# A change to a kernel

A Trainium2 kernel in raw Bass for eight cores. Each change is traced through the code before it is run; then its result is given, and at the end why.

## The inputs

From the reference program:

~~~python
kernel_name = 'mk_decoder_preln_d1_seqx_r4_030a76'
~~~

The reference program's inputs, by name, type and shape, before any split over the cores:

~~~text
x: float32 [8, 256, 256]
ctx_1024: float32 [8, 77, 256]
L0_attn_Wq: float32 [256, 256]
L0_attn_Wk: float32 [256, 256]
L0_attn_Wv: float32 [256, 256]
L0_attn_Wo: float32 [256, 256]
L0_xattn_Wq: float32 [256, 256]
L0_xattn_bq: float32 [256]
L0_xattn_Wk: float32 [256, 256]
L0_xattn_bk: float32 [256]
L0_xattn_Wv: float32 [256, 256]
L0_xattn_bv: float32 [256]
L0_xattn_Wo: float32 [256, 256]
L0_xattn_bo: float32 [256]
L0_ffn_w1: float32 [1024, 256]
L0_ffn_conv_w: float32 [1024, 1, 3]
L0_ffn_conv_b: float32 [1024]
L0_ffn_w2: float32 [256, 1024]
~~~

## The kernel

This version passes the check below. Parts that the changes do not touch are left out, as marked.

~~~python
from contextlib import ExitStack
import numpy as np
import concourse.bass as bass
from concourse import mybir
ALU = mybir.AluOpType
ACT = mybir.ActivationFunctionType
AX = mybir.AxisListType
F32 = mybir.dt.float32
BF16 = mybir.dt.bfloat16
NCORES = 8
P = 128
T, D = 256, 256
TT = T // P
DK = D // P
NH, HD = 16, 16
NS = 77
FH = 1024
NC = FH // P
ROW = 32
Q_NORM, K_NORM, INV_POS, INV_NEG = HD, HD + 1, HD + 2, HD + 3
DROWS = HD + 4
PAIRS = NH // 2
G = 4
NG = NH // G
GROUPS = TT * NG
CH = G * TT * P
L8 = P // HD
XB = G * NS
EPS = 1e-5
TINY = 1e-16
HUGE = 1e16
RMAX = 1e6
ROUND = 12582912.0
ONE_ROOT = (4, 5, 6, 7)
ACT_RELU = (0, 1)
POOL_SUMS = (0, 1, 2, 3)
IN_B = (1, 3, 5)
CONV_PAIRS = (0, 1)
SILU_ORDER = (0, 2, 3, 1)
POOL_YZ = (1,)
ACT_ZQ = 3
ZQ_ORDER = (0, 2, 3, 1)
TAPS = 3
def layer(nc, x, ctxT, wqk, wv, wo, xwq, xbqk, xwkv, xbv, xwo, xbo, w1, cw, cb, w2, ident_d, parity_d, out):
    with ExitStack() as stack:
        def sb(name, shape, dt=F32):
            return stack.enter_context(nc.sbuf_tensor(name, shape, dt))
        def ps(name, shape):
            return stack.enter_context(nc.psum_tensor(name, shape, F32))
        def sem(name):
            return stack.enter_context(nc.semaphore(name))
# ... lines 52 to 67 left out
        CW, CB = sb("CW", [P, NC, 3]), sb("CB", [P, NC])
        wsum, wmean, wrec = sb("wsum", [P, 2, 2]), sb("wmean", [P, 2]), sb("wrec", [P, 2])
        X = sb("X", [P, TT, D])
        XN = sb("XN", [P, TT, D])
        XNT = sb("XNT", [P, DK, T])
        NRM = sb("NRM", [P, TT, 2, NH])
        ONE_N, NOT0, INV = (sb(s, [P, TT, 2, NH]) for s in ("ONE_N", "NOT0", "INV"))
        OTHER = sb("OTHER", [P, 2, TT, NH])
        E = sb("E", [P, 3, TT, NH, ROW])
        QKT = sb("QKT", [P, NG, 2, T])
        INVT = sb("INVT", [P, NG, T])
        V = sb("V", [P, TT, NH, ROW])
        U = sb("U", [P, GROUPS, CH])
        S = sb("S", [P, GROUPS, CH])
        R1 = sb("R1", [P, GROUPS - len(ONE_ROOT), CH])
        SQ = R1[:, 0, :].rearrange("p (t s h d) -> p t s h d", t=TT, s=2, d=HD)
        OT = sb("OT", [P, TT, NG * P])
        RZ = sb("RZ", [P, TT, NH])
        Z = sb("Z", [P, TT, D])
        ZT = sb("ZT", [P, TT, DK, P])
        CT = sb("CT", [P, DK, NS])
        KX = sb("KX", [P, DK, 2, NS])
        VX = sb("VX", [NS, NH, ROW])
        X1B = sb("X1B", [P, TT, D])
        EXNT = sb("EXNT", [P, TT, DK, P])
        QX = sb("QX", [P, TT, DK, P])
        MX = sb("MX", [P, TT, NH])
        def late(first, n, form="p c -> p c", **sizes):
            place = E[:, :, :, :, :].rearrange("p s t h r -> p (s t h r)")
            return place[:, first:first + n].rearrange(form, **sizes)
        PX = R1[:, :, :].rearrange("p m c -> p (m c)")[:, 0:TT * NH * NS].rearrange("p (t h s) -> p t h s", t=TT, s=NS)
        PXT = sb("PXT", [NS, TT, NH, P])
        OX = late(0, L8 * P, "p (l t) -> p l t", l=L8)
        RX = sb("RX", [P, 2, 4, G])
        ZX = late(L8 * P, G * P, "p (j l d) -> p j l d", j=G, l=L8)
        ZXT = sb("ZXT", [P, DK, T])
        X2 = sb("X2", [P, TT, D])
        FXN = sb("FXN", [P, TT, D])
        XQT = sb("XQT", [P, DK, T], BF16)
# ... lines 107 to 109 left out
        HC = U[:, 0:3, :].rearrange("p m c -> p (m c)")[:, 0:NC * (T + 2)].rearrange("p (c t) -> p c t", c=NC)
        Y = S[:, 0:2, :].rearrange("p m c -> p (m c)").rearrange("p (c t) -> p c t", c=NC)
        HM = sb("HM", [P, TT, NC // 2])
        YZ = S[:, 2:4, :].rearrange("p m c -> p (m c)").rearrange("p (c t) -> p c t", c=NC)
        ZQ = U[:, 3, :].bitcast(BF16).rearrange("p (c t) -> p c t", c=NC)
        TAP = S[:, NG:NG + 2, :].rearrange("p m c -> p (m c)")[:, 0:TAPS * 2 * len(CONV_PAIRS) * P].rearrange("p (k c f) -> p k c f", k=TAPS, f=P)
        OUT = Z
        pA = ps("pA", [P, 4, 512])
        pB_banks = ps("pB", [P, 4, 512])
        pB = [pB_banks[:, i, :] for i in range(4)]
# ... lines 120 to 140 left out
        pv_full, ot_read, ob_full, rz_made, z_made, zT_full, zT_read, y_full = (
            sem(s) for s in ("pv_full", "ot_read", "ob_full", "rz_made", "z_made", "zT_full", "zT_read", "y_full"))
        x1b_made, exT_full, exT_read, qx_full, qx_read, sx_full, mx_made, sx_read, px_made = (
            sem(s) for s in ("x1b_made", "exT_full", "exT_read", "qx_full", "qx_read", "sx_full", "mx_made", "sx_read", "px_made"))
        pT_full, xo_full, ox_put, xb_full, rx_made, zx_made, zxT_full, yx_full, x2_made = (
            sem(s) for s in ("pT_full", "xo_full", "ox_put", "xb_full", "rx_made", "zx_made", "zxT_full", "yx_full", "x2_made"))
        am_made, iv_made, f_rounded, xq_full, xq_read, sr_full, sr_read = (
            sem(s) for s in ("am_made", "iv_made", "f_rounded", "xq_full", "xq_read", "sr_full", "sr_read"))
# ... lines 149 to 153 left out
        def y_bank(tt):
            return (pA[:, 0, 0:D], pB[1][:, 0:D])[tt]
        sources = (lambda tt: X[:, tt, :], y_bank, lambda tt: pA[:, tt, 0:D])
        for s, src, dst in zip("BEF", sources, (XN, XN, FXN)):
            norms[s] = dict(src=src, dst=dst, st=sb(s + "st", [P, TT, 6]), mv=sb(s + "mv", [P, TT, 2]),
                            ve=sb(s + "ve", [P, TT]), rs=sb(s + "rs", [P, TT]), stats=sem(s + "_stats"),
                            moments=sem(s + "_moments"), vareps=sem(s + "_vareps"), rstd=sem(s + "_rstd"), xn=sem(s + "_xn"))
        x_v = x.rearrange("b (t p) d -> p (b t) d", p=P)
        out_v = out.rearrange("b (t p) d -> p (b t) d", p=P)
        def flat(ap):
            return ap.rearrange("p a b -> p (a b)")
        def dve_stats(v, s, tt):
            n = norms[s]
            v.bn_stats(n["st"][:, tt, :], n["src"](tt)).then_inc(n["stats"], 1)
        def dve_variance(v, s, tts):
            n, a, m = norms[s], tts[0], tts[-1] + 1
            v.wait_ge(n["stats"], m)
            for tt in tts:
                v.bn_aggr(n["mv"][:, tt, :], n["st"][:, tt, :]).then_inc(n["moments"], 1)
            v.wait_ge(n["moments"], m)
            v.tensor_scalar(n["ve"][:, a:m], n["mv"][:, a:m, 1], EPS, None, ALU.add).then_inc(n["vareps"], len(tts))
        def dve_moments(v, s, tts):
            for tt in tts:
                dve_stats(v, s, tt)
            dve_variance(v, s, tts)
        def pool_rstd(g, s, tts):
            n, a, m = norms[s], tts[0], tts[-1] + 1
            g.wait_ge(n["vareps"], m)
            g.tensor_tensor(n["rs"][:, a:m], n["ve"][:, a:m], minus_half[:, a:m], ALU.pow).then_inc(n["rstd"], len(tts))
        def dve_normalise(v, s, tt):
            n = norms[s]
            v.wait_ge(n["rstd"], tt + 1)
            v.tensor_scalar(n["dst"][:, tt, :], n["src"](tt), n["mv"][:, tt, 0:1], n["rs"][:, tt:tt + 1],
                            ALU.subtract, ALU.mult).then_inc(n["xn"], 1)
        def pe_transposes(pe, bank, src, tt):
            for k in range(DK):
                last = pe.transpose(bank[:, k * P:(k + 1) * P], src[:, tt, k * P:(k + 1) * P], ident[:, :])
            return last
        def pe_warm(pe, n, bank, src):
            for _ in range(n):
                pe.matmul(bank, src[:, :], src[:, :].unsqueeze(1).broadcast_to([P, 4, P]), start=True, stop=True)
        def pe_xT(pe, tt):
            pe.wait_ge(norms["B"]["xn"], tt + 1)
            pe_transposes(pe, pB[tt], XN, tt).then_inc(xT_full, 1)
        def pe_qk(pe, k):
            pe.wait_ge(wqk_in[k], 16)
            for tt in range(TT):
                pe.wait_ge(xT_read, tt + 1)
                last = pe.matmul(pB[2 + tt][:, :], XNT[:, k, tt * P:(tt + 1) * P], Wqk[:, k, :], start=(k == 0), stop=(k == DK - 1))
                if k == DK - 1:
                    last.then_inc(qk_full, 1)
        def pe_v(pe):
            for tt in range(TT):
                for k in range(DK):
                    last = pe.matmul(pB[0][:, tt * D:(tt + 1) * D], XNT[:, k, tt * P:(tt + 1) * P], Wv[:, k, :], start=(k == 0), stop=(k == DK - 1))
            last.then_inc(v_full, 1)
        CHUNKS = [("QK", 0), ("INV", 0), ("QK", 1), ("QK", 2), ("INV", 1), ("QK", 3)]
        ACT_CHUNKS = (0, 3, 5)
        DVE_CHUNKS = (1, 2, 4)
        def chunk_read(pe, n):
            which = n in DVE_CHUNKS
            pe.wait_ge(eT_read[which], (ACT_CHUNKS, DVE_CHUNKS)[which].index(n) + 1)
        def chunk_bank(n):
            return pB[1 + (n + 1) % 3]
        def pe_eT(pe, n):
# ... lines 219 to 223 left out
            if n >= 3:
                chunk_read(pe, n - 3)
            bank = chunk_bank(n)
            parts = ((1, c), (0, c)) if what == "QK" else ((2, 2 * c), (2, 2 * c + 1))
            for i, (s, heads) in enumerate(parts):
                if n == 0 and s == 0:
                    pe.wait_ge(i_put, 4)
                for tt in range(TT):
                    o = (i * TT + tt) * P
                    last = pe.transpose(bank[:, o:o + P], E[:, s, tt, G * heads:G * (heads + 1), :].rearrange("p h r -> p (h r)"), ident[:, :])
            last.then_inc(eT_full, 1)
        def chunk_put(copy, n):
            what, c = CHUNKS[n]
            dst = QKT[:, c] if what == "QK" else INVT[:, 2 * c:2 * c + 2]
            return copy(dst.rearrange("p s t -> p (s t)"), chunk_bank(n)[:, :]).then_inc(eT_read[n in DVE_CHUNKS], 1)
        def group_banks(m):
            return pB_banks if m in IN_B else pA
        def pe_group(pe, m):
            qh, c = divmod(m, NG)
# ... lines 243 to 253 left out
            for left, first in ((QKT[:, c, 0], 0), (INVT[:, c], T)):
                for kt in range(TT):
                    for i in range(G):
                        rows, o = slice(ROW * i, ROW * i + DROWS), first + kt * P
                        last = pe.matmul(banks[:, i, o:o + P], left[rows, kt * P:(kt + 1) * P], QKT[rows, c, 1, qh * P:(qh + 1) * P], start=True, stop=True)
            last.then_inc(r_full, 1)
        def distances(m):
            return group_banks(m)[:, :, 0:T]
        def inverses(m):
            return group_banks(m)[:, :, T:2 * T]
# ... lines 264 to 272 left out
                for kt in range(TT):
                    last = pe.matmul(pB[0][ROW * i:ROW * (i + 1), g * P:(g + 1) * P], V[:, kt, G * g + i, :], w[:, i, kt, :],
                                     start=(kt == 0), stop=(kt == TT - 1))
            last.then_inc(pv_full, 1)
        def pe_ob(pe, tt):
            pe.wait_ge(ot_read, tt + 1)
            for g in range(NG):
                last = pe.transpose(pB[1 - tt][:, g * P:(g + 1) * P], OT[:, tt, g * P:(g + 1) * P], ident[:, :])
            last.then_inc(ob_full, 1)
        def pe_zT(pe, tt):
            pe.wait_ge(z_made, tt + 1)
            pe.wait_ge(*((w_mean, 1) if tt == 0 else (kv_read, 5)))
            pe_transposes(pe, pB[2 + tt][:, 0:D], Z, tt).then_inc(zT_full, 1)
        def pe_residual(pe, bank, src, tt):
            pe.matmul(bank, ident[:, :], src[:, tt, :], start=True, stop=False)
        def pe_y(pe, tt):
            pe.wait_ge(zT_read, tt + 1)
            for k in range(DK):
                last = pe.matmul(y_bank(tt), ZT[:, tt, k, :], Wo[:, k, :], start=False, stop=(k == DK - 1))
            last.then_inc(y_full, 1)
        def pe_kv(pe):
            pe.wait_ge(ctx_in, 16 * 5)
            pe.wait_ge(u_made, IN_B[-1] + 1)
            for o in range(DK):
                for k in range(DK):
                    pe.matmul(pB[3][:, o * NS:(o + 1) * NS], XWkv[:, k, o * P:(o + 1) * P], CT[:, k, :], start=(k == 0), stop=(k == DK - 1))
            for k in range(DK):
                last = pe.matmul(pB[3][0:NS, D:2 * D], CT[:, k, :], XWkv[:, k, D:2 * D], start=(k == 0), stop=(k == DK - 1))
            last.then_inc(kv_full, 1)
        def pe_wtot(pe):
            pe.wait_ge(w_abs, 4)
            pe.wait_ge(c_set, 4)
            pe.wait_ge(u_made, IN_B[-1] + 1)
            for n in range(2):
                last = pe.matmul(pB[2][:, 0:2], ones[:, :], wsum[:, n, :], start=(n == 0), stop=(n == 1))
            last.then_inc(w_tot, 1)
        def pe_exT(pe, tt):
            pe.wait_ge(norms["E"]["xn"], tt + 1)
            pe_transposes(pe, pB[2 + tt][:, 0:D], XN, tt).then_inc(exT_full, 1)
        def pe_qx(pe, tt):
            pe.wait_ge(exT_read, tt + 1)
            for o in range(DK):
                for k in range(DK):
                    last = pe.matmul(pB[2 + tt][:, D + o * P:D + (o + 1) * P], XWq[:, k, o * P:(o + 1) * P], EXNT[:, tt, k, :], start=(k == 0), stop=(k == DK - 1))
            last.then_inc(qx_full, 1)
        def pe_sx(pe, tt, b):
            pe.wait_ge(qx_read, DK * (tt + 1))
            if tt == 0:
                pe.wait_ge(x1b_made, 1)
                pe.wait_ge(kv_read, 5)
            else:
                pe.wait_ge(pT_read[b % 2], b // 2 + 1)
            rows = slice(ROW * b, ROW * (b + 1))
            for o in range(DK):
                last = pe.matmul(pA[:, b, o * 2 * NS:(o + 1) * 2 * NS], QX[rows, tt, o, :],
                                 KX[rows, o].rearrange("p e s -> p (e s)"), start=True, stop=True)
            last.then_inc(sx_full, 1)
        def pe_pT(pe, tt, b):
            pe.wait_ge(px_made, NG * tt + b + 1)
            for j in range(G):
                last = pe.transpose(pA[0:NS, b, j * P:(j + 1) * P], PX[:, tt, G * b + j, :], ident[:, :])
            last.then_inc(pT_full, 1)
        def pe_xo(pe, tt, b):
            pe.wait_ge(pT_read[b % 2], NG // 2 * tt + b // 2 + 1)
            if b == 0:
                pe.wait_ge(x1b_made, TT)
            if b == 0 and tt == 1:
                pe.wait_ge(ox_put, 2)
            for i in range(G):
                h = 8 * (i // 2) + 2 * b + i % 2
                g, j = divmod(h, G)
                bank = pB[1] if tt == 0 else pB[g // 2]
                last = pe.matmul(bank[ROW * j:ROW * (j + 1), g * P:(g + 1) * P], VX[:, h, :], PXT[:, tt, G * b + i, :], start=True, stop=True)
            last.then_inc(xo_full, 1)
        def pe_xb(pe, i):
            if i == 0:
                pe.wait_ge(ox_put, 6)
            for l in range(4):
                last = pe.transpose(pB[2 + i][:, l * P:(l + 1) * P], OX[:, 4 * i + l, :], ident[:, :])
            last.then_inc(xb_full, 1)
        def pe_zxT(pe):
            pe.wait_ge(zx_made, 2)
            pe.wait_ge(qx_read, DK * TT)
            for j in range(G):
                last = pe.transpose(pB[3 * (j // 2)][:, j % 2 * P:(j % 2 + 1) * P], ZX[:, j].rearrange("p l d -> p (l d)"), ident[:, :])
            last.then_inc(zxT_full, 1)
        def pe_yx(pe, tt):
            for k in range(DK):
                if tt == 0:
                    for read in zxT_read:
                        pe.wait_ge(read, k + 1)
                last = pe.matmul(pA[:, tt, 0:D], ZXT[:, k, tt * P:(tt + 1) * P], XWo[:, k, :], start=False, stop=(k == DK - 1))
            last.then_inc(yx_full, 1)
        def pe_xqT(pe, tt):
            pe.wait_ge(f_rounded, tt + 1)
            pe_transposes(pe, (pB[3], pB[0])[tt][:, 0:D], FXN, tt).then_inc(xq_full, 1)
        def pe_spread(pe, column, bank, full):
            for tt in range(TT):
                last = pe.matmul(bank[:, tt * P:(tt + 1) * P], column[:, tt:tt + 1].broadcast_to([P, P]), ident[:, :], start=True, stop=True)
            last.then_inc(full, 1)
        def pe_srow(pe):
            pe.wait_ge(iv_made, 1)
            pe_spread(pe, iv[:, 0], pB[1], sr_full)
        def pe_zrow(pe):
            pe.wait_ge(z_step, 2)
            pe_spread(pe, rc[:, 1], pB[1], zr_full)
            pe_spread(pe, rc[:, 1], pB[2], zr2_full)
        def pe_h(pe, i):
            if i == 0:
                pe.wait_ge(xq_read, TT)
                pe.wait_ge(w_ready, 1)
                pe.wait_ge(x2_made, TT)
            for c in (2 * i, 2 * i + 1):
                for k in range(DK):
                    last = pe.matmul(pA[:, i, (c % 2) * T:(c % 2 + 1) * T], W1[:, k, c * P:(c + 1) * P], XQT[:, k, :], start=(k == 0), stop=(k == DK - 1))
            last.then_inc(h_full, 1)
        def conv_bank(c):
            return pB[(2, 3, 0, 2)[c]][:, 0:T]
        def pe_conv(pe, c):
            i = c // 2
            pe.wait_ge(h_read, i + 1)
            if c == 3:
                pe.wait_ge(act_made, 1)
            pe.wait_ge(taps_made, TAPS)
            pe.wait_ge(edge_set, 1)
            for k in range(TAPS):
                last = pe.matmul(conv_bank(c), TAP[:, k, 2 * CONV_PAIRS.index(i) + c % 2, :], HC[:, c, k:k + T],
                                 start=(k == 0), stop=(k == TAPS - 1))
            last.then_inc(conv_full, 1)
        def pe_hT(pe, i):
            pe.wait_ge(h_read, i + 1)
            pe.wait_ge(act_made, 2 * SILU_ORDER.index(i) + 2)
            for tt in range(TT):
                for c in range(2):
                    last = pe.transpose(pA[:, i, (tt * 2 + c) * P:(tt * 2 + c + 1) * P], Y[:, 2 * i + c, tt * P:(tt + 1) * P], ident[:, :])
            last.then_inc(hT_full, 1)
        def pe_f(pe):
            pe.wait_ge(w_ready, 2)
            for i in range(NC // 2):
                if ZQ_ORDER[i] == ACT_ZQ:
                    pe.wait_ge(zq_made_a, 1)
                else:
                    pe.wait_ge(zq_made, DVE_ZQ.index(ZQ_ORDER[i]) + 1)
                chunks = (2 * ZQ_ORDER[i], 2 * ZQ_ORDER[i] + 1)
# ... lines 417 to 422 left out
        def dve_sum(v, tt):
            v.wait_ge(qk_sq, tt + 1)
            v.tensor_reduce(NRM[:, tt], SQ[:, tt], AX.X, ALU.add).then_inc(n_sum, 1)
        def qk_heads(tt):
            return pB[2 + tt][:, :].rearrange("p (s h d) -> p s h d", s=2, d=HD)
# ... lines 428 to 444 left out
        def dve_eT(v, n):
            v.wait_ge(eT_full, n + 1)
            chunk_put(v.tensor_copy, n)
        def group_of(place, m):
            return place[:, m, :].rearrange("p (i t) -> p i t", i=G)
        def dve_recip(v, m):
            v.wait_ge(r_full, m + 1)
            v.tensor_scalar(group_of(U, m), inverses(m), RMAX, -2.0, ALU.min, ALU.mult).then_inc(rm_made, 1)
        def dve_u(v, m):
            if m in ACT_RELU:
                v.wait_ge(d_made, ACT_RELU.index(m) + 1)
                v.scalar_tensor_tensor(out=group_of(U, m), in0=inverses(m), scalar=RMAX, in1=group_of(S, m),
                                       op0=ALU.min, op1=ALU.mult).then_inc(u_made, 1)
            else:
                v.wait_ge(rm_made, m - len(ACT_RELU) + 1)
                v.scalar_tensor_tensor(out=group_of(U, m), in0=distances(m), scalar=0.0, in1=group_of(U, m),
                                       op0=ALU.min, op1=ALU.mult).then_inc(u_made, 1)
        def dve_x(v, m):
            v.wait_ge(u_made, m + 1)
            v.scalar_tensor_tensor(out=S[:, m, :], in0=U[:, m, :], scalar=1.0, in1=U[:, m, :], op0=ALU.add, op1=ALU.mult).then_inc(u_x, 1)
        def dve_kv(v):
            v.wait_ge(kv_full, 1)
            for o in range(DK):
                for e in range(2):
                    v.tensor_scalar(KX[:, o, e, :], pB[3][:, o * NS:(o + 1) * NS], bqk[:, 1, o:o + 1], parity[:, e:e + 1], ALU.add, ALU.mult).then_inc(kv_read, 1)
            v.wait_ge(c_set, 3)
            v.tensor_tensor(VX[:, :, 0:HD], pB[3][0:NS, D:2 * D].rearrange("p (h d) -> p h d", d=HD),
                            bv[:, :].rearrange("p (h d) -> p h d", d=HD), ALU.add).then_inc(kv_read, 1)
        def dve_ot(v, tt):
            v.wait_ge(pv_full, NG * (tt + 1))
            v.tensor_copy(OT[:, tt, :], pB[0][:, :]).then_inc(ot_read, 1)
        def dve_z(v, tt):
            v.wait_ge(ob_full, tt + 1)
            o = pB[1 - tt][:, :].rearrange("p (h c) -> p h c", c=ROW)
            v.reciprocal(RZ[:, tt, :], o[:, :, HD]).then_inc(rz_made, 1)
            v.wait_ge(rz_made, tt + 1)
            v.tensor_tensor(Z[:, tt, :].rearrange("p (h d) -> p h d", d=HD), o[:, :, 0:HD],
                            RZ[:, tt, :].unsqueeze(2).broadcast_to([P, NH, HD]), ALU.mult).then_inc(z_made, 1)
        def dve_x1b(v, tt):
            v.wait_ge(late_in, 16 * 6)
            v.tensor_tensor(X1B[:, tt, :], norms["E"]["src"](tt), bo[:, :], ALU.add).then_inc(x1b_made, 1)
        def dve_zT(v, tt):
            v.wait_ge(zT_full, tt + 1)
            v.tensor_copy(flat(ZT[:, tt]), pB[2 + tt][:, 0:D]).then_inc(zT_read, 1)
        def dve_exT(v, tt):
            v.wait_ge(exT_full, tt + 1)
            v.tensor_copy(flat(EXNT[:, tt]), pB[2 + tt][:, 0:D]).then_inc(exT_read, 1)
        def dve_qx(v, tt):
            v.wait_ge(qx_full, tt + 1)
            for o in range(DK):
                v.tensor_scalar(QX[:, tt, o, :], pB[2 + tt][:, D + o * P:D + (o + 1) * P], bqk[:, 0, o:o + 1], None, ALU.add).then_inc(qx_read, 1)
        def dve_max(v, tt, b):
            v.wait_ge(sx_full, NG * tt + b + 1)
            s = pA[:, b, 0:XB].rearrange("p (h s) -> p h s", s=NS)
            v.tensor_reduce(MX[:, tt, G * b:G * (b + 1)], s, AX.X, ALU.max).then_inc(mx_made, 1)
        def dve_less_max(v, tt, b):
            s = pA[:, b, 0:XB].rearrange("p (h s) -> p h s", s=NS)
            v.wait_ge(mx_made, NG * tt + b + 1)
            v.tensor_tensor(PX[:, tt, G * b:G * (b + 1), :], s, MX[:, tt, G * b:G * (b + 1)].unsqueeze(2).broadcast_to([P, G, NS]),
                            ALU.subtract).then_inc(sx_read, 1)
        def dve_softmax(v, tt):
            for b in range(NG):
                dve_max(v, tt, b)
                if b:
                    dve_less_max(v, tt, b - 1)
            dve_less_max(v, tt, NG - 1)
        def dve_pT(v, tt, b):
            v.wait_ge(pT_full, NG * tt + b + 1)
            v.tensor_copy(flat(PXT[:, tt, G * b:G * (b + 1), :]), pA[0:NS, b, :]).then_inc(pT_read[b % 2], 1)
        def dve_zx(v, i):
            v.wait_ge(xb_full, i + 1)
            o = pB[2 + i][:, :].rearrange("p (l j c) -> p l j c", l=4, j=G)
            v.reciprocal(RX[:, i], o[:, :, :, HD]).then_inc(rx_made, 1)
            v.wait_ge(rx_made, i + 1)
            v.tensor_tensor(ZX[:, :, 4 * i:4 * i + 4, :].rearrange("p j l d -> p l j d"), o[:, :, :, 0:HD],
                            RX[:, i].unsqueeze(3).broadcast_to([P, 4, G, HD]), ALU.mult).then_inc(zx_made, 1)
        def dve_zxT(v):
            v.wait_ge(zxT_full, 1)
            zxT_put(v.tensor_copy, 1)
        def dve_centre(v, tt):
            n = norms["F"]
            v.wait_ge(n["moments"], tt + 1)
            v.tensor_scalar(n["dst"][:, tt, :], n["src"](tt), n["mv"][:, tt, 0:1], None, ALU.subtract).then_inc(n["xn"], 1)
        def act_centre(a, tt):
            n = norms["F"]
            a.wait_ge(n["moments"], tt + 1)
            a.activation(n["dst"][:, tt, :], n["src"](tt), ACT.Identity, scale=-1.0, bias=n["mv"][:, tt, 0:1]).then_inc(n["xn"], 1)
        def dve_absmax(v, tt):
            v.wait_ge(norms["F"]["xn"], tt + 1)
            v.tensor_reduce(am[:, 0, tt:tt + 1], FXN[:, tt, :], AX.X, ALU.max, apply_absolute_value=True).then_inc(am_made, 1)
        def dve_centre_x(v, tt):
            n = norms["B"]
            dve_stats(v, "B", tt)
            v.wait_ge(n["stats"], tt + 1)
            v.bn_aggr(n["mv"][:, tt, :], n["st"][:, tt, :]).then_inc(n["moments"], 1)
            v.wait_ge(n["moments"], tt + 1)
            v.tensor_scalar(XN[:, tt, :], X[:, tt, :], n["mv"][:, tt, 0:1], None, ALU.subtract).then_inc(n["xn"], 1)
        def dve_vareps_x(v):
            n = norms["B"]
            v.tensor_scalar(n["ve"][:, :], n["mv"][:, :, 1], EPS, None, ALU.add).then_inc(n["vareps"], TT)
        def dve_largest(v, tt):
            n = norms["F"]
            v.wait_ge(n["rstd"], tt + 1)
            v.wait_ge(am_made, tt + 1)
            v.tensor_scalar(ac[:, 0, tt:tt + 1], am[:, 0, tt:tt + 1], n["rs"][:, tt:tt + 1], 1e-5, ALU.mult, ALU.max).then_inc(f_step[tt], 1)
        def dve_largest_recip(v, tt):
            v.wait_ge(f_step[tt], 1)
            v.reciprocal(rc[:, 0, tt:tt + 1], ac[:, 0, tt:tt + 1]).then_inc(f_step[tt], 1)
        def dve_quant_scale(v, tt):
            v.wait_ge(f_step[tt], 2)
            v.tensor_scalar(sc[:, tt:tt + 1], rc[:, 0, tt:tt + 1], norms["F"]["rs"][:, tt:tt + 1], (127.0, -127.0)[tt], ALU.mult, ALU.mult).then_inc(f_step[tt], 1)
        def dve_quant(v, tt):
            v.wait_ge(f_step[tt], 3)
            v.tensor_scalar(FXN[:, tt, :], FXN[:, tt, :], sc[:, tt:tt + 1], ROUND, ALU.mult, ALU.add).then_inc(f_rounded, 1)
        def dve_unscale(v):
            v.tensor_scalar(iv[:, 0, :], ac[:, 0, :], wmean[:, 0:1], 1.0 / 127.0, ALU.mult, ALU.mult).then_inc(iv_made, 1)
        def dve_edges(v):
            v.wait_ge(pv_full, NG)
            v.memset(HC[:, :, 0:T + 2:T + 1], 0.0).then_inc(edge_set, 1)
        def dve_h(v, i):
            v.wait_ge(h_full, i + 1)
            if i == 0:
                v.wait_ge(sr_read, 1)
            v.tensor_tensor(HC[:, 2 * i:2 * i + 2, 1:T + 1], pA[:, i, :].rearrange("p (c t) -> p c t", c=2),
                            srow[:, :].unsqueeze(1).broadcast_to([P, 2, T]), ALU.mult).then_inc(h_read, 1)
        def dve_taps(v, i):
            v.wait_ge(edge_set, 1)
            for n, c in enumerate((2 * i, 2 * i + 1)):
                v.wait_ge(tap1, 2 * DVE_PAIRS.index(i) + n + 1)
                v.scalar_tensor_tensor(out=Y[:, c, :], in0=HC[:, c, 0:T], scalar=CW[:, c, 0:1], in1=Y[:, c, :], op0=ALU.mult, op1=ALU.add).then_inc(tap0, 1)
            for n, c in enumerate((2 * i, 2 * i + 1)):
                v.wait_ge(tap0, 2 * DVE_PAIRS.index(i) + n + 1)
                v.scalar_tensor_tensor(out=Y[:, c, :], in0=HC[:, c, 2:T + 2], scalar=CW[:, c, 2:3], in1=Y[:, c, :], op0=ALU.mult, op1=ALU.add).then_inc(tap2, 1)
        def dve_hm(v, i):
            v.wait_ge(hT_full, SILU_ORDER.index(i) + 1)
            v.tensor_reduce(HM[:, :, i], pA[:, i, :].rearrange("p (t c) -> p t c", t=TT), AX.X, ALU.max, apply_absolute_value=True).then_inc(hm_step, 1)
        def dve_quant2(v):
            v.wait_ge(hm_step, NC // 2)
            v.tensor_reduce(am[:, 1, :], HM[:, :, :], AX.X, ALU.max).then_inc(hm_made, 1)
            v.wait_ge(hm_made, 1)
            v.tensor_scalar(ac[:, 1, :], am[:, 1, :], 1e-5, 1.0 / 127.0, ALU.max, ALU.mult).then_inc(z_step, 1)
            v.wait_ge(z_step, 1)
            v.reciprocal(rc[:, 1, :], ac[:, 1, :]).then_inc(z_step, 1)
            v.tensor_scalar(iv[:, 1, :], ac[:, 1, :], wmean[:, 1:2], None, ALU.mult).then_inc(z_step, 1)
        def scale_y(e, i, row, done):
            e.tensor_tensor(YZ[:, 2 * i:2 * i + 2, :], Y[:, 2 * i:2 * i + 2, :], row.unsqueeze(1).broadcast_to([P, 2, T]), ALU.mult).then_inc(done, 1)
        def dve_zq(v, i):
            if i in POOL_YZ:
                v.wait_ge(yz_made_p, POOL_YZ.index(i) + 1)
            else:
                v.wait_ge(yz_made, DVE_YZ.index(i) + 1)
            v.tensor_scalar(flat(ZQ[:, 2 * i:2 * i + 2, :]), flat(YZ[:, 2 * i:2 * i + 2, :]), ROUND, ROUND, ALU.add, ALU.subtract).then_inc(zq_made, 1)
        def dve_out(v, tt):
            v.wait_ge(f_full, tt + 1)
            v.wait_ge(x2_made, tt + 1)
            v.wait_ge(z_step, 3)
            v.scalar_tensor_tensor(out=OUT[:, tt, :], in0=(pB[3], pB[0])[tt][:, 0:D], scalar=iv[:, 1, tt:tt + 1],
                                   in1=X2[:, tt, :], op0=ALU.mult, op1=ALU.add).then_inc(o_made, 1)
        def act_wsum(a, i, n):
            a.wait_ge(wst_in[i], 16)
            a.activation(S[:, NG + 2 * i + n, :], Wst[:, i, n * FH:(n + 1) * FH], ACT.Abs, accum_out=wsum[:, n, i:i + 1]).then_inc(w_abs, 1)
        def dve_wsum(v, i, n):
            v.wait_ge(wst_in[i], 16)
            v.tensor_reduce(wsum[:, n, i:i + 1], Wst[:, i, n * FH:(n + 1) * FH], AX.X, ALU.add, apply_absolute_value=True).then_inc(w_abs, 1)
        def dve_wmean(v):
            v.wait_ge(w_tot, 1)
            v.tensor_scalar(wmean[:, :], pB[2][:, 0:2], 1.0 / (D * FH), 1e-5, ALU.mult, ALU.max).then_inc(w_mean, 1)
            v.wait_ge(w_mean, 1)
            v.reciprocal(wrec[:, :], wmean[:, :]).then_inc(w_rec, 1)
        def pool_wround(g, i):
            g.wait_ge(w_rec, 1)
            g.tensor_scalar(Wst[:, i, :], Wst[:, i, :], wrec[:, i:i + 1], ROUND, ALU.mult, ALU.add).then_inc(w_scaled[i], 1)
        def dve_wcut(v, i, n):
            v.wait_ge(w_scaled[i], 1)
            half = Wst[:, i, n * FH:(n + 1) * FH]
            v.tensor_scalar(half, half, ROUND - 1.0, ROUND + 1.0, ALU.max, ALU.min).then_inc(w_cut[i], 1)
        def pool_wput(g, i):
            g.wait_ge(w_cut[i], 2)
            dst = (W1, W2)[i][:, :, :].rearrange("p a b -> p (a b)")
            g.tensor_scalar(dst, Wst[:, i, :], 1.0, -ROUND, ALU.mult, ALU.add).then_inc(w_ready, 1)
        def act_xT(a, tt):
            a.wait_ge(xT_full, tt + 1)
            a.activation(XNT[:, :, tt * P:(tt + 1) * P], pB[tt][:, 0:D].rearrange("p (k t) -> p k t", k=DK), ACT.Copy).then_inc(xT_read, 1)
        def act_sq(a, tt):
            a.wait_ge(qk_full, tt + 1)
            a.wait_ge(norms["B"]["rstd"], TT)
            a.activation(SQ[:, tt], qk_heads(tt), ACT.Square, scale=norms["B"]["rs"][:, tt:tt + 1]).then_inc(qk_sq, 1)
        def act_qk(a, tt):
            a.activation(E[:, 0:2, tt, :, 0:HD], qk_heads(tt), ACT.Identity, scale=norms["B"]["rs"][:, tt:tt + 1]).then_inc(qk_put, 1)
        def act_v(a):
            a.wait_ge(v_full, 1)
            a.wait_ge(c_set, 2)
            for tt in range(TT):
                last = a.activation(V[:, tt, :, 0:HD], pB[0][:, tt * D:(tt + 1) * D].rearrange("p (h d) -> p h d", d=HD), ACT.Identity,
                                    scale=norms["B"]["rs"][:, tt:tt + 1])
            last.then_inc(v_read, 1)
        def act_eT(a, n):
            a.wait_ge(eT_full, n + 1)
            chunk_put(lambda dst, src: a.activation(dst, src, ACT.Copy), n)
        def act_distances(a, m):
            a.wait_ge(r_full, m + 1)
            a.activation(group_of(S, m), distances(m), ACT.Relu, scale=-2.0).then_inc(d_made, 1)
        def act_root(a, m):
            if m in ONE_ROOT:
                a.wait_ge(u_x, ONE_ROOT.index(m) + 1)
                a.activation(S[:, m, :], S[:, m, :], ACT.Sqrt).then_inc(s_made, 1)
            else:
                a.wait_ge(u_made, m + 1)
                a.activation(S[:, m, :], U[:, m, :], ACT.Sqrt)
                a.activation(R1[:, m, :], U[:, m, :], ACT.Sqrt, bias=1.0).then_inc(s_made, 1)
        def act_ln(a, m, n):
            if m in POOL_SUMS:
                a.wait_ge(sum_made, POOL_SUMS.index(m + n - 1) + 1)
            else:
                a.wait_ge(last_sum_made, DVE_SUMS.index(m + n - 1) + 1)
            bias, scale = (1.0, 2.0) if m in ONE_ROOT else (0.0, 1.0)
            a.activation(S[:, m:m + n, :], U[:, m:m + n, :], ACT.Ln, bias=bias, scale=scale).then_inc(ln_made, n)
        def act_weights(a, m, n):
            a.wait_ge(ln_made, m + n)
            a.activation(U[:, m:m + n, :], S[:, m:m + n, :], ACT.Exp, scale=-1.0 if m in ONE_ROOT else -2.0).then_inc(w_made, n)
        def act_px(a, tt, b):
            a.wait_ge(sx_read, NG * tt + b + 1)
            p = PX[:, tt, G * b:G * (b + 1), :].rearrange("p h s -> p (h s)")
            a.activation(p, p, ACT.Exp, scale=HD ** -0.5).then_inc(px_made, 1)
        def act_ot(a, tt):
            a.wait_ge(pv_full, NG * (tt + 1))
            a.activation(OT[:, tt, :], pB[0][:, :], ACT.Copy).then_inc(ot_read, 1)
        def act_pT(a, tt, b):
            a.wait_ge(pT_full, NG * tt + b + 1)
            a.activation(flat(PXT[:, tt, G * b:G * (b + 1), :]), pA[0:NS, b, :], ACT.Copy).then_inc(pT_read[b % 2], 1)
        def xo_put(copy, tt, b, bank, gs):
            dst = OX[:, :, :].rearrange("p l (b g r) -> p b g r l", b=2, g=NG)[:, b, gs, tt * L8:(tt + 1) * L8, :]
            return copy(dst, bank.rearrange("p (g r b l) -> p b g r l", g=NG, b=2, l=L8)[:, b, gs]).then_inc(ox_put, 1)
        def act_xo(a, tt):
            a.wait_ge(xo_full, NG * (tt + 1))
            for b in range(2):
                xo_put(lambda dst, src: a.activation(dst, src, ACT.Copy), tt, b, pB[1 - tt], slice(0, (NG, 2)[tt]))
        def dve_xo(v):
            v.wait_ge(xo_full, NG * TT)
            for b in range(2):
                xo_put(v.tensor_copy, 1, b, pB[1], slice(2, NG))
        def zxT_put(copy, i):
            for k in range(DK):
                dst = ZXT[:, k, :].rearrange("p (g j r) -> p j g r", g=NG, j=G)[:, 2 * i:2 * i + 2]
                src = pB[3 * i][:, 0:2 * P].rearrange("p (j b g r) -> p b j g r", j=2, b=DK, g=NG)[:, k]
                copy(dst, src).then_inc(zxT_read[i], 1)
        def act_zxT(a):
            a.wait_ge(zxT_full, 1)
            zxT_put(lambda dst, src: a.activation(dst, src, ACT.Copy), 0)
        def act_x2(a, tt):
            a.wait_ge(norms["F"]["xn"], tt + 1)
            a.activation(X2[:, tt, :], norms["F"]["src"](tt), ACT.Copy).then_inc(x2_made, 1)
        def act_xqT(a, tt):
            a.wait_ge(xq_full, tt + 1)
            a.activation(XQT[:, :, tt * P:(tt + 1) * P], (pB[3], pB[0])[tt][:, 0:D].rearrange("p (k t) -> p k t", k=DK),
                         ACT.Identity, bias=minus_round[:, :]).then_inc(xq_read, 1)
        def act_row(a, full, bank, row, read):
            a.wait_ge(full, 1)
            a.activation(row[:, :], bank[:, 0:T], ACT.Copy).then_inc(read, 1)
        def act_tap1(a, i):
            a.wait_ge(h_read, i + 1)
            for c in (2 * i, 2 * i + 1):
                a.activation(Y[:, c, :], HC[:, c, 1:T + 1], ACT.Identity, bias=CB[:, c:c + 1], scale=CW[:, c, 1:2]).then_inc(tap1, 1)
        def act_zq(a):
            i = ACT_ZQ
            a.wait_ge(yz_made, DVE_YZ.index(i) + 1)
            a.activation(YZ[:, 2 * i:2 * i + 2, :], YZ[:, 2 * i:2 * i + 2, :], ACT.Identity, bias=plus_round[:, :]).then_inc(yz_rounded, 1)
            a.wait_ge(yz_rounded, 1)
            a.activation(ZQ[:, 2 * i:2 * i + 2, :], YZ[:, 2 * i:2 * i + 2, :], ACT.Identity, bias=minus_round[:, :]).then_inc(zq_made_a, 1)
        def act_silu(a, i):
            if i in CONV_PAIRS:
                for c in (2 * i, 2 * i + 1):
                    a.wait_ge(conv_full, 2 * CONV_PAIRS.index(i) + c % 2 + 1)
                    a.activation(Y[:, c, :], conv_bank(c), ACT.Silu, bias=CB[:, c:c + 1]).then_inc(act_made, 1)
            else:
                a.wait_ge(tap2, 2 * DVE_PAIRS.index(i) + 2)
                y = flat(Y[:, 2 * i:2 * i + 2, :])
                a.activation(y, y, ACT.Silu).then_inc(act_made, 2)
        def add_roots(e, m, made):
            e.wait_ge(s_made, m + 1)
            a, b = (U, S) if m in ONE_ROOT else (S, R1)
            e.tensor_tensor(U[:, m, :], a[:, m, :], b[:, m, :], ALU.add).then_inc(made, 1)
        def pool_taps(g):
            g.wait_ge(w_made, NG + 2)
            g.wait_ge(late_in, 16 * 6)
            n = 2 * len(CONV_PAIRS)
            for k in range(TAPS):
                g.tensor_tensor(TAP[:, k], ident[:, :].unsqueeze(1).broadcast_to([P, n, P]), CW[:, 0:n, k].unsqueeze(2).broadcast_to([P, n, P]), ALU.mult).then_inc(taps_made, 1)
        def out_half(e, tt):
            e.wait_ge(o_made, tt + 1)
            e.dma_start(out_v[:, tt, :], OUT[:, tt, :]).then_inc(out_done, 16)
        block = stack.enter_context(nc.Block())
        DVE_SUMS = [m for m in range(GROUPS) if m not in POOL_SUMS]
        halves = range(TT)
        DVE_PAIRS = [i for i in range(NC // 2) if i not in CONV_PAIRS]
        DVE_YZ = [0, ACT_ZQ, 2]
        DVE_ZQ = [i for i in ZQ_ORDER if i != ACT_ZQ]
        @block.sync
        def _(sp):
            sp.dma_start(X[:, :, :], x_v).then_inc(x_in, 16)
            sp.dma_start(ident[:, :], ident_d).then_inc(id_in, 16)
            for k in range(DK):
                sp.dma_start(Wqk[:, k, :], wqk[k * P:(k + 1) * P, :]).then_inc(wqk_in[k], 16)
            sp.dma_start(Wv[:, :, :], wv.rearrange("(k p) o -> p k o", p=P)).then_inc(wv_in, 16)
            sp.dma_start(Wst[:, 0, :].rearrange("p (k o) -> p k o", k=DK), w1.rearrange("(k p) o -> p k o", p=P)).then_inc(wst_in[0], 16)
            sp.dma_start(Wst[:, 1, :].rearrange("p (k o) -> p k o", k=NC), w2.rearrange("(k p) o -> p k o", p=P)).then_inc(wst_in[1], 16)
            for dst, src in ((CT[:, :, :], ctxT.rearrange("b (k p) s -> p (b k) s", p=P)),
                             (XWkv[:, :, :], xwkv.rearrange("(k p) o -> p k o", p=P)),
                             (bqk[:, :, :], xbqk), (bv[:, :], xbv.partition_broadcast(NS)), (parity[:, :], parity_d)):
                sp.dma_start(dst, src).then_inc(ctx_in, 16)
            for dst, src in ((Wo[:, :, :], wo.rearrange("(k p) o -> p k o", p=P)),
                             (XWq[:, :, :], xwq.rearrange("(k p) o -> p k o", p=P)),
                             (XWo[:, :, :], xwo.rearrange("(k p) o -> p k o", p=P)),
                             (bo[:, :], xbo.partition_broadcast(P)), (CW[:, :, :], cw), (CB[:, :], cb)):
                sp.dma_start(dst, src).then_inc(late_in, 16)
            out_half(sp, 0)
            sp.wait_ge(out_done, 16 * TT)
# ... lines 762 to 767 left out
            g.wait_ge(e_set, 1)
            g.memset(E[:, 1, :, :, INV_POS:DROWS], 0.0).then_inc(e_set, 1)
            pool_rstd(g, "B", (0, 1))
            g.wait_ge(norms["B"]["xn"], TT)
            g.memset(V[:, :, :, HD:ROW], 1.0).then_inc(c_set, 1)
            g.memset(VX[:, :, HD:ROW], 1.0).then_inc(c_set, 1)
            g.memset(ones[:, :], 1.0).then_inc(c_set, 1)
            g.memset(minus_round[:, :], -ROUND).then_inc(c_set, 1)
            g.memset(plus_round[:, :], ROUND).then_inc(c_set, 1)
            g.wait_ge(id_in, 16)
            g.tensor_copy(ident_b[:, :], ident[:, :]).then_inc(id_made, 1)
            for m in POOL_SUMS:
                add_roots(g, m, sum_made)
            pool_rstd(g, "E", (0,))
            g.wait_ge(last_sum_made, len(DVE_SUMS))
            for i in range(2):
                pool_wround(g, i)
            pool_taps(g)
            pool_rstd(g, "E", (1,))
            g.wait_ge(w_cut[1], 2)
            for i in range(2):
                pool_wput(g, i)
            for tt in halves:
                pool_rstd(g, "F", (tt,))
            g.wait_ge(zr_read, 1)
            for i in POOL_YZ:
                scale_y(g, i, zrow[:, :], yz_made_p)
        @block.scalar
        def _(a):
            a.preload_act_table(ACT.Sqrt)
            for tt in halves:
                act_xT(a, tt)
            for tt in halves:
                act_sq(a, tt)
            for tt in halves:
                act_qk(a, tt)
            act_v(a)
            act_eT(a, 0)
            for n in range(2):
                act_wsum(a, 0, n)
            act_distances(a, 0)
            act_eT(a, 3)
            act_eT(a, 5)
            act_wsum(a, 1, 0)
            act_distances(a, 1)
            for m in range(NG):
                act_root(a, m)
            a.preload_act_table_set("natural_log_exp_and_others")
            for m in (0, 2):
                act_ln(a, m, 2)
                act_weights(a, m, 2)
            a.preload_act_table(ACT.Sqrt)
            for m in range(NG, 2 * NG):
                act_root(a, m)
            a.preload_act_table_set("natural_log_exp_and_others")
            act_ln(a, NG, 2)
            act_weights(a, NG, 2)
            act_ln(a, NG + 2, 2)
            for m in (NG + 2, NG + 3):
                act_weights(a, m, 1)
            act_ot(a, 1)
            for bs in ((0, 1), (2, 3)):
                for b in bs:
                    act_px(a, 0, b)
                for b in bs:
                    act_pT(a, 0, b)
            act_xo(a, 0)
            for b in range(NG):
                act_px(a, 1, b)
            for b in range(1, NG, 2):
                act_pT(a, 1, b)
            act_xo(a, 1)
            act_zxT(a)
            a.preload_act_table(ACT.Silu)
            act_x2(a, 0)
            act_centre(a, 1)
            act_x2(a, 1)
            for tt in halves:
                act_xqT(a, tt)
            act_row(a, sr_full, pB[1], srow, sr_read)
            for i in DVE_PAIRS:
                act_tap1(a, i)
            for i in SILU_ORDER:
                act_silu(a, i)
            act_row(a, zr2_full, pB[2], zrow, zr_read)
            act_zq(a)
            out_half(a, 1)
        @block.vector
        def _(v):
            v.wait_ge(x_in, 16)
            for tt in halves:
                dve_centre_x(v, tt)
            dve_vareps_x(v)
            for tt in halves:
                dve_sum(v, tt)
            dve_norms(v)
            dve_eT(v, 1)
            dve_eT(v, 2)
            dve_eT(v, 4)
            dve_u(v, 0)
            dve_wsum(v, 1, 1)
            for m in range(1, GROUPS - 1):
                if m not in ACT_RELU:
                    dve_recip(v, m)
                dve_u(v, m)
            for m in ONE_ROOT[:-1]:
                dve_x(v, m)
            dve_recip(v, GROUPS - 1)
            dve_u(v, GROUPS - 1)
            dve_wmean(v)
            dve_x(v, GROUPS - 1)
            dve_ot(v, 0)
            add_roots(v, NG, last_sum_made)
            add_roots(v, NG + 1, last_sum_made)
            dve_z(v, 0)
            add_roots(v, NG + 2, last_sum_made)
            dve_zT(v, 0)
            add_roots(v, NG + 3, last_sum_made)
            v.wait_ge(y_full, 1)
            dve_moments(v, "E", (0,))
            dve_x1b(v, 0)
            dve_normalise(v, "E", 0)
            dve_exT(v, 0)
            dve_kv(v)
            dve_qx(v, 0)
            dve_max(v, 0, 0)
            dve_max(v, 0, 1)
            dve_z(v, 1)
            dve_less_max(v, 0, 0)
            dve_zT(v, 1)
            dve_less_max(v, 0, 1)
            dve_max(v, 0, 2)
            dve_less_max(v, 0, 2)
            v.wait_ge(y_full, TT)
            dve_moments(v, "E", (1,))
            dve_x1b(v, 1)
            dve_max(v, 0, 3)
            dve_normalise(v, "E", 1)
            dve_less_max(v, 0, 3)
            dve_exT(v, 1)
            for n in range(2):
                dve_wcut(v, 0, n)
            dve_qx(v, 1)
            dve_wcut(v, 1, 0)
            dve_softmax(v, 1)
            dve_wcut(v, 1, 1)
            for b in range(0, NG, 2):
                dve_pT(v, 1, b)
            dve_edges(v)
            dve_xo(v)
            for i in range(2):
                dve_zx(v, i)
            dve_zxT(v)
            v.wait_ge(yx_full, 1)
            dve_stats(v, "F", 0)
            dve_variance(v, "F", (0,))
            dve_centre(v, 0)
            v.wait_ge(yx_full, TT)
            dve_stats(v, "F", 1)
            dve_absmax(v, 0)
            dve_variance(v, "F", (1,))
            dve_largest(v, 0)
            dve_largest_recip(v, 0)
            dve_absmax(v, 1)
            dve_quant_scale(v, 0)
            dve_largest(v, 1)
            dve_quant(v, 0)
            dve_largest_recip(v, 1)
            dve_quant_scale(v, 1)
            dve_quant(v, 1)
            dve_unscale(v)
            for i in range(NC // 2):
                dve_h(v, i)
            for i in DVE_PAIRS:
                dve_taps(v, i)
            for i in SILU_ORDER:
                dve_hm(v, i)
            dve_quant2(v)
            v.wait_ge(zr_full, 1)
            scale_y(v, 0, pB[1][:, 0:T], yz_made)
            dve_zq(v, 0)
            scale_y(v, ACT_ZQ, pB[1][:, 0:T], yz_made)
            scale_y(v, 2, pB[1][:, 0:T], yz_made)
            dve_zq(v, 2)
            dve_zq(v, 1)
            for tt in halves:
                dve_out(v, tt)
        @block.tensor
        def _(pe):
            pe.wait_ge(id_in, 16)
            for tt in halves:
                pe_xT(pe, tt)
            for k in range(DK):
                pe_qk(pe, k)
            pe.wait_ge(wv_in, 16)
            pe_v(pe)
            pe_eT(pe, 0)
            pe_eT(pe, 1)
            pe_group(pe, 0)
            for n in range(2, len(CHUNKS)):
                pe_eT(pe, n)
            for m in range(1, GROUPS):
                pe_group(pe, m)
            pe_wtot(pe)
            for m in range(NG):
                pe_pv(pe, m)
            pe_kv(pe)
            pe_ob(pe, 0)
            pe.wait_ge(u_made, GROUPS)
            pe.wait_ge(late_in, 16 * 6)
            pe_residual(pe, y_bank(0), X, 0)
            pe_zT(pe, 0)
            pe_y(pe, 0)
            pe_residual(pe, y_bank(1), X, 1)
            pe_pv(pe, NG)
            pe_exT(pe, 0)
            pe_pv(pe, NG + 1)
            pe_qx(pe, 0)
            pe_pv(pe, NG + 2)
            pe_pv(pe, NG + 3)
            for b in range(NG):
                pe_sx(pe, 0, b)
            pe_ob(pe, 1)
            pe_zT(pe, 1)
            pe_y(pe, 1)
            for b in range(NG - 1):
                pe_pT(pe, 0, b)
            pe_exT(pe, 1)
            pe_pT(pe, 0, NG - 1)
            for b in (0, 1):
                pe_xo(pe, 0, b)
            pe_qx(pe, 1)
            for b in (2, 3):
                pe_xo(pe, 0, b)
            for b in range(NG):
                pe_sx(pe, 1, b)
            for b in range(NG):
                pe_pT(pe, 1, b)
            for b in range(NG):
                pe_xo(pe, 1, b)
            for i in range(2):
                pe_xb(pe, i)
            pe.wait_ge(x1b_made, TT)
            for read in pT_read:
                pe.wait_ge(read, TT * NG // 2)
            for tt in halves:
                pe_residual(pe, pA[:, tt, 0:D], X1B, tt)
            pe_zxT(pe)
            for tt in halves:
                pe_yx(pe, tt)
            pe_warm(pe, 7, pA[:, 3, :], ident_b)
            pe_xqT(pe, 0)
            pe_xqT(pe, 1)
            pe_srow(pe)
            for i in range(NC // 2):
                pe_h(pe, i)
            for c in range(3):
                pe_conv(pe, c)
            for i in SILU_ORDER[:2]:
                pe_hT(pe, i)
            pe_conv(pe, 3)
            for i in SILU_ORDER[2:]:
                pe_hT(pe, i)
            pe_warm(pe, 3, pB[3][:, :], ident_b)
            pe_zrow(pe)
            pe_warm(pe, 2, pB[3][:, :], ident_b)
            pe_f(pe)
def kernel(**inputs):
    import concourse.bacc as bacc
    from concourse.bass_utils import run_bass_kernel_spmd
    g = {k: np.asarray(v) for k, v in inputs.items()}
    feature = np.arange(P)
    shared = {
        "wqk": np.concatenate([g["L0_attn_Wq"].T, g["L0_attn_Wk"].T], 1),
        "wv": g["L0_attn_Wv"].T,
        "wo": g["L0_attn_Wo"].T,
        "xwq": g["L0_xattn_Wq"],
        "xbqk": np.stack([g["L0_xattn_bq"].reshape(DK, P).T, g["L0_xattn_bk"].reshape(DK, P).T], 1),
        "xwkv": np.concatenate([g["L0_xattn_Wk"], g["L0_xattn_Wv"]], 1),
        "xbv": g["L0_xattn_bv"],
        "xwo": g["L0_xattn_Wo"],
        "xbo": g["L0_xattn_bo"],
        "w1": g["L0_ffn_w1"].T,
        "cw": g["L0_ffn_conv_w"].reshape(NC, P, 3).transpose(1, 0, 2),
        "cb": g["L0_ffn_conv_b"].reshape(NC, P).T,
        "w2": g["L0_ffn_w2"].T,
        "ident": np.eye(P, dtype=np.float32),
        "parity": np.stack([(feature // HD) % 2 == e for e in range(2)], 1).astype(np.float32),
    }
    per_core = []
    for b in range(NCORES):
        mine = {"x": g["x"][b:b + 1], "ctxT": g["ctx_1024"][b:b + 1].transpose(0, 2, 1)} | shared
        per_core.append({f"in_{name}": np.ascontiguousarray(a) for name, a in mine.items()})
    nc = bacc.Bacc("TRN2", target_bir_lowering=False, num_devices=NCORES)
    args = [nc.dram_tensor(name, a.shape, mybir.dt.from_np(a.dtype), kind="ExternalInput").ap() for name, a in per_core[0].items()]
    args.append(nc.dram_tensor("out", (1, T, D), F32, kind="ExternalOutput").ap())
    layer(nc, *args)
    r = run_bass_kernel_spmd(nc, per_core, core_ids=list(range(NCORES)))
    return np.concatenate([r.results[b]["out"] for b in range(NCORES)], 0)
~~~

## The check

Each version is built for the chip and then run in the instruction-level simulator with its race detector on. The run must end, and the outputs must be finite and agree with the reference within bounds. A version can fail by a data race, a semaphore race, a deadlock, NaN or inf, wrong values, a read of memory that it has not written, or a refusal by the build. The simulator fills memory that was never written with NaN and refuses most reads of bytes that still belong to an earlier tile.

## Change 1, to the kernel above

~~~diff
--- before.py
+++ after.py
@@ -336,12 +336,12 @@
             pe.wait_ge(pT_read[b % 2], NG // 2 * tt + b // 2 + 1)
             if b == 0:
                 pe.wait_ge(x1b_made, TT)
-            if b == 0 and tt == 1:
-                pe.wait_ge(ox_put, 2)
+            if b == 0 and tt == 0:
+                pe.wait_ge(qx_read, DK)
             for i in range(G):
                 h = 8 * (i // 2) + 2 * b + i % 2
                 g, j = divmod(h, G)
-                bank = pB[1] if tt == 0 else pB[g // 2]
+                bank = pB[2] if tt == 0 else pB[g // 2]
                 last = pe.matmul(bank[ROW * j:ROW * (j + 1), g * P:(g + 1) * P], VX[:, h, :], PXT[:, tt, G * b + i, :], start=True, stop=True)
             last.then_inc(xo_full, 1)
         def pe_xb(pe, i):
@@ -677,12 +677,12 @@
             return copy(dst, bank.rearrange("p (g r b l) -> p b g r l", g=NG, b=2, l=L8)[:, b, gs]).then_inc(ox_put, 1)
         def act_xo(a, tt):
             a.wait_ge(xo_full, NG * (tt + 1))
-            for b in range(2):
-                xo_put(lambda dst, src: a.activation(dst, src, ACT.Copy), tt, b, pB[1 - tt], slice(0, (NG, 2)[tt]))
-        def dve_xo(v):
-            v.wait_ge(xo_full, NG * TT)
-            for b in range(2):
-                xo_put(v.tensor_copy, 1, b, pB[1], slice(2, NG))
+            for b in range(2)[tt - 1:]:
+                xo_put(lambda dst, src: a.activation(dst, src, ACT.Copy), tt, b, pB[2 - 2 * tt], slice(0, (NG, 2)[tt]))
+        def dve_xo(v, tt):
+            v.wait_ge(xo_full, NG * (tt + 1))
+            for b in range(1 + tt):
+                xo_put(v.tensor_copy, tt, b, pB[2 - tt], slice(2 * tt, NG))
         def zxT_put(copy, i):
             for k in range(DK):
                 dst = ZXT[:, k, :].rearrange("p (g j r) -> p j g r", g=NG, j=G)[:, 2 * i:2 * i + 2]
@@ -831,11 +831,11 @@
                     act_px(a, 0, b)
                 for b in bs:
                     act_pT(a, 0, b)
-            act_xo(a, 0)
             for b in range(NG):
                 act_px(a, 1, b)
             for b in range(1, NG, 2):
                 act_pT(a, 1, b)
+            act_xo(a, 0)
             act_xo(a, 1)
             act_zxT(a)
             a.preload_act_table(ACT.Silu)
@@ -913,8 +913,9 @@
             dve_wcut(v, 1, 1)
             for b in range(0, NG, 2):
                 dve_pT(v, 1, b)
+            dve_xo(v, 0)
             dve_edges(v)
-            dve_xo(v)
+            dve_xo(v, 1)
             for i in range(2):
                 dve_zx(v, i)
             dve_zxT(v)
@@ -990,17 +991,16 @@
             pe_ob(pe, 1)
             pe_zT(pe, 1)
             pe_y(pe, 1)
-            for b in range(NG - 1):
+            for b in (0, 1):
                 pe_pT(pe, 0, b)
             pe_exT(pe, 1)
-            pe_pT(pe, 0, NG - 1)
-            for b in (0, 1):
-                pe_xo(pe, 0, b)
+            pe_pT(pe, 0, 2)
             pe_qx(pe, 1)
-            for b in (2, 3):
-                pe_xo(pe, 0, b)
+            pe_pT(pe, 0, 3)
             for b in range(NG):
                 pe_sx(pe, 1, b)
+            for b in range(NG):
+                pe_xo(pe, 0, b)
             for b in range(NG):
                 pe_pT(pe, 1, b)
             for b in range(NG):
~~~

### Trace

1. Hunks in order.
   - `pe_xo`: the wait `ox_put, 2` (tt=1, b=0) goes. A wait `qx_read, DK` (tt=0, b=0) comes. The tt=0 bank moves from `pB[1]` to `pB[2]`.
   - `act_xo` / `dve_xo`: tt=0 copies are split between ScalarE and VectorE; `dve_xo` gains `tt`.
   - ScalarE: `act_xo(a, 0)` moves behind the tt=1 `act_px` and `act_pT`.
   - VectorE: `dve_xo(v, 0)` added before `dve_edges`; `dve_xo(v, 1)` after it.
   - TensorE: the order is now pT(0,0), pT(0,1), exT(1), pT(0,2), qx(1), pT(0,3), four sx(1), four xo(0), four pT(1), four xo(1).

2. Are the slices right? In `act_xo`, `range(2)[tt - 1:]` is `range(2)[-1:]` for tt=0, so b=1 only. For tt=1 it is `range(2)[0:]`, so b=0 and 1. Its bank `pB[2 - 2 * tt]` gives `pB[2]`, then `pB[0]`. In `dve_xo`, `range(1 + tt)` gives b=0, then b=0 and 1; `pB[2 - tt]` gives `pB[2]`, then `pB[1]`; `slice(2 * tt, NG)` gives g=0..3, then g=2..3. The writer uses `pB[2]` for tt=0 and `pB[g // 2]` for tt=1, so g=0,1 lie in `pB[0]` and g=2,3 in `pB[1]`. Every (tt, b, g) is copied once, from the right bank.

3. Does `ox_put` still reach 6? ScalarE gives 1 and 2, VectorE 1 and 2, which makes 6. The only remaining wait is `pe.wait_ge(ox_put, 6)` in `pe_xb`, which needs all of them, so mixed incrementers cannot satisfy it early.

4. Is `pB[2]` free when xo(0,0) writes it? Earlier contents were zT(0) and exT(0) in columns 0:256 and qx(0) in columns 256:512. Their readers are `dve_zT(0)`, `dve_exT(0)` and the two `dve_qx(0)` instructions. VectorE's last increments are `qx_read` 1 and 2, and `pe.wait_ge(qx_read, DK)` with DK=2 covers them. `dve_wmean` also read it, and `pe_zT(0)` waited on `w_mean`. The following write, xb(0), waits for `ox_put` 6, which includes both copies from `pB[2]`.

5. What did the removed `ox_put, 2` protect? It kept xo(1), writing `pB[1]`, behind the ScalarE copies of xo(0) from `pB[1]`. That data is now in `pB[2]`. Other old occupants of `pB[1]` are ob(0), whose reader `dve_z(0)` finishes before `pe_zT(0)` passes `z_made` 1, and y(1), read by `dve_stats("E")`, `dve_x1b(1)` and `dve_normalise("E", 1)`. The last is not covered by `x1b_made`, but `pe_exT(1)` waits for `norms["E"]["xn"]` 2 and precedes every xo. For `pB[0]`, the reader `dve_z(1)` finishes before `pe_zT(1)` passes `z_made` 2. Nothing is exposed by the removal.

6. Does the new TensorE order deadlock? exT(1) needs E xn 2, which needs y(1) and sx_full 4 for `dve_max(0,3)`; all are issued earlier. pT(0,2) needs `px_made` 3; VectorE's less_max(0,2) precedes the wait for y. qx(1) needs `exT_read` 2; before it VectorE performs `dve_less_max(0,3)`, which needs only sx. pT(0,3) needs `px_made` 4, already on its way. sx(1,b) needs `qx_read` 4 and `pT_read[b % 2]` of 1,1,2,2; ScalarE supplies these from act_pT(0,0..3) without needing xo. xo(0,b) needs the same pT_read counts. pT(1,b) needs `px_made` 5..8, for which ScalarE no longer stops at `act_xo(a, 0)`. xo(1,0) needs `pT_read[0]` 3, from dve_pT(1,0), which stands before `dve_xo(v, 0)`. `xo_full` 4 arrives before pT(1) is even issued. No cycle.

7. Do the OX writes collide? OX is a view of E's first columns; E's readers finished with the eT chunks. VectorE writes b=0 and ScalarE b=1 of the same l range, disjoint elements. PX and PXT keep their old ordering: pT(1,b) overwrites `pA[:, b]` only after `px_made`, behind `sx_read`.

8. Who reads `pB[2]` together? ScalarE: `a.wait_ge(xo_full, NG * (tt + 1))`, i.e. 4, then one activation from `pB[2]`, all 128 partitions. VectorE: the same wait for 4, then one tensor_copy from `pB[2]`, all 128 partitions. Can something order the pair? ScalarE's previous instruction is act_pT(1,3), gated by `pT_full` 8; VectorE's is dve_pT(1,2), gated by `pT_full` 7. Neither copy waits on anything the other increments; `ox_put` is waited on only by TensorE. The pair is unordered both ways.

9. Does that matter for two reads? The Trainium skill's PSUM page says that ScalarE and VectorE touching one bank × quadrant at once raises a collision, read against read included, with disjoint columns no excuse, and that colliding readers mostly return wrong data. Both copies span all four quadrants of one bank.

10. Can they meet in time? From the end L of less_max(1,3): ScalarE still has px(1,3), then pT(1,1) and pT(1,3), reaching its copy near L + 1.7 µs. VectorE has wcut(1,1), pT(1,0) and pT(1,2), reaching its copy near L + 2 µs. Each copy lasts about 0.4 µs, so an overlap is plausible, though these sums are coarse.

11. Is shared reading usual in the code? The old xo(1) put g=0,1 for ScalarE and g=2,3 for VectorE in separate banks. `pe_zrow` spreads the row twice, into `pB[1]` for VectorE and `pB[2]` for ScalarE. zxT uses `pB[0]` and `pB[3]`. `act_x2` waits on F's xn after VectorE's read of that bank, and `dve_u` waits on `d_made`. The printed code separates these engines by bank or by semaphore; the new pair has neither.

12. The remaining places are legal: VectorE copies PSUM to SBUF with the same pattern shape as before, and no new tensor is allocated. dve_norms, pe_eT, pe_f, pe_group and pe_pv are partly unseen, but none stands between these two copies.

13. Weighing: counts, bank reuse, ordering on TensorE and values all close. The one open finding is the unordered ScalarE and VectorE read of bank `pB[2]`. The forecast is a PSUM bank conflict reported as a race; the doubt is whether the detector treats two reads as a conflict, or whether the two copies miss each other in time.

Verdict before the run: it fails with a data race (chance of passing: 33 in 100).

### Result

The version failed with a data race.

~~~text
PsumBankConflict: PSUM bank conflict (core 0): Activation READ(pB) and the earlier DVE READ(pB) both use PSUM bank 6, partitions 0-31, and nothing orders them: the earlier instruction is DVE instruction #99 and engine Activation is only synchronized with DVE instructions through #95.
Prior Instruction I-463 : DVE TensorCopy wait:S[xo_full]>=4 out=[dt.float32@E_set:[[3072, 128], [16, 4], [1, 8], [128, 8]]] in=[dt.float32@pB_set+1024:[[2048, 128], [16, 32], [1, 8]]]  update:S[ox_put]++1
Current Instruction I-231 : ACT Activation wait:S[xo_full]>=4 out=[dt.float32@E_set+64:[[3072, 128], [16, 4], [1, 8], [128, 8]]] in=[dt.float32@pB_set+1032:[[2048, 128], [16, 32], [1, 8]], 0, 1, 0] func=ActivationFunctionType.Copy  update:S[ox_put]++1
~~~

## Trying a fix

Steps 8 and 9 found this fault. I-463 is `dve_xo(v, 0)` and I-231 `act_xo(a, 0)`, both reading `pB[2]`, bank 6, behind `xo_full` 4; ScalarE knows VectorE only through #95, not #99. The ScalarE copy must wait for VectorE's first `ox_put`.

~~~diff
--- before.py
+++ after.py
@@ -678,4 +678,6 @@
         def act_xo(a, tt):
             a.wait_ge(xo_full, NG * (tt + 1))
+            if tt == 0:
+                a.wait_ge(ox_put, 1)
             for b in range(2)[tt - 1:]:
                 xo_put(lambda dst, src: a.activation(dst, src, ACT.Copy), tt, b, pB[2 - 2 * tt], slice(0, (NG, 2)[tt]))
~~~

At that wait only VectorE can have raised `ox_put`: ScalarE's own increments follow it, and VectorE's later two follow the counted one. `dve_xo(v, 0)` needs only `pT_full` 7 and `xo_full` 4, which ScalarE's earlier instructions feed, so no cycle appears. The total stays 6 for `pe_xb`. At tt=1 the engines read `pB[0]` and `pB[1]`. The remaining risk is another conflict in the new order that the first one hid. Chance of passing: 91 in 100.

The patched version passed the check.

The run confirms that ordering the two copies removes the conflict, and the check reported no second fault; the patched version was not run on a chip. The patch cures the fault and gives up the overlap of the two tt=0 copies. "needs only `pT_full` 7 and `xo_full` 4" is false: `dve_xo(v, 0)` itself waits for `xo_full` alone, and VectorE's queue before it also waits for `sx_full` 8 and `w_scaled[1]`.

## Why change 1 failed

The deciding rule comes from the Trainium skill's PSUM page: two engines may not touch one bank × quadrant at once, reads included.

The original kernel left both tt=0 copies to ScalarE and split the tt=1 copies by bank. On a chip, by that page, overlapping reads would raise the collision error and mostly return wrong data; whether these two overlap there was not run.

The trace in hindsight. The forecast was right. Step 8 decided it, and step 9 supplied the rule for two reads. The trace's counts hold: `ox_put` 6, `pT_full` 8 and 7, `qx_read` 2.

One clause is false. Step 6: "`xo_full` 4 arrives before pT(1) is even issued". TensorE never waits on `xo_full`; queue order and in-order matmul completion are all that follow. The deadlock finding survives, and the patched version ran to its end.

Step 10's times were estimates, and the message reports missing order, not timing. The result settles step 13's doubt: the detector counts two reads as a conflict. Steps 8 and 9 rest on printed lines and the skill page; step 7's remark on E's readers cannot be fully checked, since `dve_norms` is left out.

To carry over. When a change splits the copies out of one PSUM bank between ScalarE and VectorE, check that a semaphore orders them or that each engine has its own bank or quadrant, since reads conflict even at disjoint columns.
